# A change to a kernel

A Trainium2 kernel in raw Bass. Each change is traced through the code before it is run; then its result is given, and at the end why.

## The inputs

From the reference program:

~~~python
kernel_name = 'mk_flamingo_gated_d1_seqx_r8_ec5a22'
~~~

The reference program's inputs, by name, type and shape:

~~~text
x: float32 [8, 128, 512]
ctx_4096: float32 [8, 128, 512]
pos_BxS2: int32 [8, 128]
mask_BxSxS2_ik0: int32 [8, 128, 128]
g_xattn: float32 [1]
g_ffn: float32 [1]
L0_xattn_Wq: float32 [512, 4096]
L0_xattn_Wk: float32 [512, 1024]
L0_xattn_Wv: float32 [512, 1024]
L0_xattn_Wo: float32 [4096, 512]
L0_ffn_gate_w: float32 [513, 3]
L0_ffn_gate_b: float32 [3]
L0_ffn_w1: float32 [3, 512, 512]
L0_ffn_b1: float32 [3, 512]
L0_ffn_w2: float32 [3, 512, 512]
L0_ffn_b2: float32 [3, 512]
~~~

## The kernel

This version passes the check below. Parts that the changes do not touch are left out, as marked.

~~~python
from contextlib import ExitStack
import concourse.bass as bass
from concourse import mybir
ALU = mybir.AluOpType
ACT = mybir.ActivationFunctionType
AX = mybir.AxisListType
F32 = mybir.dt.float32
F32R = mybir.dt.float32r
I32 = mybir.dt.int32
P = 128
B = 8
E = 512
EC = E // P
H, KVH, D = 32, 8, 128
HG = H // KVH
GH = KVH // HG
HALF = D // 2
MAX_POS = 512
NX = 3
VISION = int(P * 0.3)
SCALE = float(D) ** -0.5
MASKED = -2.0 ** 100
LN_EPS = 1e-5
UNITS = KVH * B
NROW = 4
NW = 4
NKV = 4
NST = 3
BH = B // 2
LAG_S, LAG_P, LAG_Y = 5, 6, 7
TILE_ORDER = "KKVKVKV" * 4 + "VVVV"
TILES_A = 28
VALUES_IN = (1, 2, 3, 4)
VALUES_AT = (2, 3, 4, 5)
KV_FIRST = 3
KV_AT = 3
FILL = LAG_S
LN_AT = (9, 11, 13, 16)
X_AT = 20
PIECES = 2 * EC
W_PER = 2 * EC
W_B = 4 * EC
W_C = W_B + KVH * W_PER
W_A = W_B + EC
AHEAD = 2
W_DVE = 2 * EC
EXPERT_ORDER = ((0, 0), (0, 1), (1, 0), (0, 2), (1, 2), (1, 1), (0, 0))
W_END = W_C + len(EXPERT_ORDER) * EC
FIRST = [(hf, e, f) for hf in range(2) for e in ((0, 1, 2), (2, 1, 0))[hf] for f in range(EC)]
SECOND = [(hf, slot, k) for hf in range(2) for slot in ((0, 1), (1, 0))[hf] for k in range(BH)]
def build(nc, x, ctx_in, pos, mask, g_xattn, g_ffn, Wq, Wk, Wv, Wo, gate_w, gate_b, w1, b1, w2, b2,
          rope_rows, k_scratch, v_scratch, out):
    with ExitStack() as stack:
        def sb(name, shape, dt=F32):
            return stack.enter_context(nc.sbuf_tensor(name, shape, dt))
        def bank(name):
            return stack.enter_context(nc.psum_tensor(name, [P, 512], F32))
        def sem(name):
            return stack.enter_context(nc.semaphore(name))
        xT = [sb(f"xT_{s}", [P, B, EC, P], F32R) for s in ("hi", "lo")]
        big = sb("big", [P, 6, 2, EC * 512], F32R)
        wraw = sb("wraw", [P, NW, 512])
        split = sb("split", [P, NST, 2, 512], F32R)
        kv = sb("kv", [P, NKV, 4, P], F32R)
        xacc = sb("xacc", [P, B, E])
# ... lines 66 to 81 left out
        mhalf = sb("mhalf", [P, B])
        nmax = sb("nmax", [P, 2, HG])
        psums = sb("psums", [P, 2, HG])
        prec = sb("prec", [P, 2, HG])
        gw = sb("gw", [P, EC, 4])
        gws = sb("gws", [P, EC, 2 * 4], F32R)
        fold = sb("fold", [2 * 4, 4])
        gwm = sb("gwm", [P, 2, NX])
        b1c = sb("b1c", [P, NX, EC])
        absum = sb("absum", [P, B])
        coef = sb("coef", [P, B, NX])
        pick_row = sb("pick_row", [P, 2 * B], I32)
        qbank = [bank("q0"), bank("q1")]
        sbanks = stack.enter_context(nc.psum_tensor("s", [P, 1024], F32))
        sbank, tbank = sbanks[:, 0:512], sbanks[:, 512:1024]
        score_parts = sbanks[:, :].rearrange("p (h m k) -> p h m k", h=HG, m=2)
        pbank = bank("pt")
        obank = bank("o")
        ybank = [bank("y0"), bank("y1")]
        rope_bank = [tbank, ybank[1]]
        trans = [pbank, obank]
        c_in = [sem(f"c_in{k}") for k in range(NROW)]
        c_hi, c_lo = sem("c_hi"), sem("c_lo")
        x_in = [sem(f"x_in{b}") for b in range(B)]
        small_in = sem("small_in")
        pos_in = sem("pos_in")
        mask_in = sem("mask_in")
        w_in = [sem(f"w_in{k}") for k in range(NW)]
        w_hi, w_lo = sem("w_hi"), sem("w_lo")
        pool_const, ident_ok = sem("pool_const"), sem("ident_ok")
        pos_step, pos_ok = sem("pos_step"), sem("pos_ok")
        rope_in = [sem(f"rope_in{k}") for k in range(2)]
        rope_t, rope_ok = sem("rope_t"), sem("rope_ok")
        limit_ok = sem("limit_ok")
        gates_ok = sem("gates_ok")
        ln_step, ln_var, ln_rstd, ln_row = sem("ln_step"), sem("ln_var"), sem("ln_rstd"), sem("ln_row")
        ln_nmr, h_nmr = sem("ln_nmr"), sem("h_nmr")
        row_t, row_hi, row_lo = sem("row_t"), sem("row_hi"), sem("row_lo")
        k_proj, k_rot, k_roped = sem("k_proj"), sem("k_rot"), sem("k_roped")
        v_proj = sem("v_proj")
        u_hi, u_lo = sem("u_hi"), sem("u_lo")
        stored = [sem(f"stored{k}") for k in range(NST)]
        kv_in = [sem(f"kv_in{k}") for k in range(NKV)]
        q_proj, q_rot, q_roped = sem("q_proj"), sem("q_rot"), sem("q_roped")
# ... lines 126 to 146 left out
        def block_of(n, s):
            return big[:, n, s, :].rearrange("p (c n) -> p c n", c=EC)
        wa = [[block_of(n, s) for s in range(2)] for n in (0, 1)]
        wb = [[block_of(n, s) for s in range(2)] for n in (2, 3)]
        w1_at = [[block_of(n, s) for s in range(2)] for n in (0, 1, 0)]
        w2_at = [[block_of(n, s) for s in range(2)] for n in (2, 3, 4)]
        w2_all = big[:, 2:2 + NX, :, :]
        cT = [[big[:, 4 + half, s, :].rearrange("p (b c t) -> p b c t", b=BH, c=EC) for half in range(2)]
              for s in range(2)]
# ... lines 156 to 171 left out
        for half in range(GH):
# ... lines 173 to 175 left out
        def w_target(n):
            if n < W_B:
                half, kind, c = n // (2 * EC), n // EC % 2, n % EC
                return (wa, wb)[kind][half], c
            kind, c = (n - W_B) // EC % 2, n % EC
            return (wa, wb)[kind][(n - W_B) // W_PER % 2], c
        def piece(s, k):
            half, c = k // EC, k % EC
            return cT[s][half][:, :, c, :]
        def staged(k):
            return rows[:, k % NROW, :].rearrange("p (b t) -> p b t", b=BH)
        def heads(ap):
            return ap.rearrange("p (h k) -> p h k", h=HG)
        PASSES = ((0, 0), (0, 1), (1, 0))
        def project(pe, bank_, stationary, moving, ready=None):
            for c in range(EC):
                if ready is not None:
                    ready(c)
                for n, (s, m) in enumerate(PASSES):
                    mm = pe.matmul(bank_[:, :], stationary(s, c), moving(m, c),
                                   start=(c == 0 and n == 0), stop=(c == EC - 1 and n == 2))
            return mm
        def project_tile(pe, bank_, weights, h, source, half, ready=None):
            for c in range(EC):
                if ready is not None:
                    ready(c)
                for n, (s, m) in enumerate(PASSES):
                    mm = pe.matmul(bank_[:, :].rearrange("p (b t) -> p b t", b=BH),
                                   weights[s][:, c, h * P:(h + 1) * P],
                                   source[m][:, half * BH:(half + 1) * BH, c, :],
                                   start=(c == 0 and n == 0), stop=(c == EC - 1 and n == 2))
            return mm
        def q_lo_count(j, b, g):
            return j + (BH - (b - LAG_S) % BH)
        def groups(eng, unit):
            for b in range(B):
                unit(0, 0, b, b, False)
            with eng.Fori(1, KVH - 2, 2) as g:
                for par in (1, 0):
                    for b in range(B):
                        unit(g + (1 - par), par, b, B, False)
            for b in range(B):
                unit(KVH - 1, 1, b, B, False)
            for b in range(LAG_Y):
                unit(KVH, 0, b, B, True)
        def lagged(par, b, lag):
            return (par if b >= lag else 1 - par), (b - lag) % B
        def tile_a(m):
            keys = TILE_ORDER[m] == "K"
            n = TILE_ORDER[:m].count(TILE_ORDER[m])
            return keys, n // B, n % B, n
        def tile_after(keys, n):
            return [m for m in range(4 * B) if tile_a(m)[0] == keys and tile_a(m)[3] == n][0] + 1
        def slot_a(m):
            slots = [k % NST for k in range(4 * B - 1)] + [0]
            return slots[m], slots[:m].count(slots[m])
        def stored_all(slot, until):
            return 16 * [slot_a(m)[0] for m in range(until)].count(slot)
        def roped_k(n):
            return (roped, scores)[n % 2]
        def q_split(s, g_half, h):
            return big[:, 4 + g_half % 2, s, h * 512:(h + 1) * 512]
        def h_bank(hb):
            return qbank[hb % 2] if hb < BH else (sbank, tbank)[hb % 2]
        gate_bank = [pbank[0:8, :], obank[0:8, :]]
        gate_rows = [rot[0:8, hf, :] for hf in range(2)]
        def is_last(g, b):
            return isinstance(g, int) and g == KVH - 1
        def bcast(row, n):
            return row.rearrange("(a n) -> a n", a=1).to_broadcast([P, n])
        def store(sp, m):
            keys, half, k, _ = tile_a(m)
            slot, _ = slot_a(m)
            sp.wait_ge(u_lo, m + 1)
            if keys:
                dst = k_scratch[half * HG + k % HG, k // HG]
            else:
                dst = v_scratch[k, :, :, half * 512:(half + 1) * 512]
            sp.dma_start(dst, split[:, slot, :, :].bitcast(F32)).then_inc(stored[slot], 16)
        def load_kv(sp, slot, g, b):
            sp.dma_start(kv[:, slot, 0:2, :].bitcast(F32), k_scratch[g, b // BH, :, :, b % BH * P:(b % BH + 1) * P]
                         ).then_inc(kv_in[slot], 16)
            sp.dma_start(kv[:, slot, 2:4, :].bitcast(F32), v_scratch[b, :, :, bass.ds(g * P, P)]
                         ).then_inc(kv_in[slot], 16)
        def expert_matrix(n):
            return EXPERT_ORDER[(n - W_C) // EC], (n - W_C) % EC
        def expert_chunk(n):
            (layer, e), k = expert_matrix(n)
            return (w1, w2)[layer][e, k * P:(k + 1) * P, :]
        def expert_target(n):
            (layer, e), k = expert_matrix(n)
            return (w1_at, w2_at)[layer][e], k
        block = stack.enter_context(nc.Block())
        @block.sync
        def _(sp):
            def w_load(n, src):
                if n >= NW:
                    sp.wait_ge(w_lo, n - NW + 1)
                return sp.dma_start(wraw[:, n % NW, :], src)
            sp.dma_start(posi[:, :], pos.rearrange("b s -> s b"), allow_slow_non_contiguous=True
                         ).then_inc(pos_in, 16)
            def c_load(k):
                if k >= NROW:
                    sp.wait_ge(c_lo, k - NROW + 1)
                sp.dma_start(rows[:, k % NROW, :], ctx_in[k // EC, k % EC]).then_inc(c_in[k % NROW], 16)
# ... lines 281 to 312 left out
            store(sp, TILES_A - 1)
            def unit(g, par, b, past, drain):
                i = g * B + b
                if not drain and past >= EC:
# ... lines 317 to 320 left out
                    elif is_last(g, b):
                        src = w1[0, (b - EC) * P:(b - EC + 1) * P, :]
                    else:
                        src = Wq[(b - EC) * P:(b - EC + 1) * P, bass.ds(g * 512 + 512, 512)]
                    sp.dma_start(wraw[:, b % NW, :], src).then_inc(w_in[b % NW], 16)
                elif drain:
                    n = W_A + KVH * W_PER + b
                    w_load(n, expert_chunk(n)).then_inc(w_in[n % NW], 16)
                if past == KV_AT:
                    for k in range(NST):
                        sp.wait_ge(stored[k], stored_all(k, TILES_A))
                    for u in range(KV_FIRST):
                        load_kv(sp, u, 0, u)
                if past >= LAG_S + KV_FIRST and (not drain or b < LAG_S):
                    _, bj = lagged(par, b, LAG_S)
                    gj = g if b >= LAG_S else g - 1
                    if past - LAG_S >= NKV or past == B:
                        if not (isinstance(g, int) and i - LAG_S < NKV):
                            sp.wait_ge(o_done, i - LAG_S - NKV + 1 + (b == 0))
                    load_kv(sp, bj % NKV, gj, bj)
                if past in VALUES_AT:
                    store(sp, TILES_A + VALUES_AT.index(past))
                if past == B and b == 0:
                    for k in range(NST):
                        sp.wait_ge(stored[k], stored_all(k, 4 * B))
            groups(sp, unit)
            sp.wait_ge(q_rot, UNITS)
            for e in range(NX):
                sp.dma_start(b2row[e], bcast(b2[e], E)).then_inc(b2_in, 16)
            for n in range(W_A + KVH * W_PER + LAG_Y, W_END):
                w_load(n, expert_chunk(n)).then_inc(w_in[n % NW], 16)
            for b in range(B):
                sp.wait_ge(f_acc, SECOND.index((b // BH, (1, 0)[b // BH], b % BH)) + 1)
                sp.dma_start(out[b], xacc[:, b, :]).then_inc(out_done, 16)
            sp.wait_ge(out_done, 16 * B)
        @block.tensor
        def _(pe):
            def transpose4(bank_, src, done):
                for c in range(4):
                    mm = pe.transpose(bank_[:, c * P:(c + 1) * P], src(c), ident[:, :])
                mm.then_inc(done, 1)
            def row_transpose(t):
                pe.wait_ge(ln_row, t + 1)
                if t >= 2:
                    pe.wait_ge(row_lo, t - 1)
                transpose4(trans[t % 2], lambda c: rows[:, t % NROW, c * P:(c + 1) * P], row_t)
            def rope_transpose(k):
                pe.wait_ge(rope_in[k // 2], 16 * BH)
                if k >= 2:
                    pe.wait_ge(rope_ok, k - 1)
                src = rope_rows_sb[k // 2]
                transpose4(rope_bank[k % 2], lambda c: src[:, 2 * (k % 2) + c // 2, c % 2 * P:(c % 2 + 1) * P], rope_t)
            pe.wait_ge(ident_ok, 2)
            def chunk_ready(first, pieces):
                def wait(c):
                    if pieces is not None:
                        pe.wait_ge(c_lo, pieces + c + 1)
                    if first is not None:
                        pe.wait_ge(w_lo, first + c + 1)
                return wait
            def value_tile(n, ready=None):
                if n >= 2:
                    pe.wait_ge(u_lo, tile_after(False, n - 2))
                if n == 1:
                    pe.wait_ge(rope_ok, 4)
                project(pe, ybank[n % 2], lambda s, c: cT[s][n % B // BH][:, n % BH, c, :],
                        lambda s, c: wb[n // B][s][:, c, :], ready=ready).then_inc(v_proj, 1)
            for m in range(TILES_A):
                keys, half, k, n = tile_a(m)
                first = (2 * half + (not keys)) * EC
                ready = None
                if n == 0:
                    ready = chunk_ready(first, 0 if keys else None)
                elif keys and n == HG:
                    ready = chunk_ready(None, EC)
                elif k == 0:
                    pe.wait_ge(w_lo, first + EC)
                if keys:
                    if n >= 2:
                        pe.wait_ge(k_rot, n - 1)
                    project_tile(pe, qbank[n % 2], wa[half], k % HG, [c[k // HG] for c in cT], 0, ready=ready).then_inc(k_proj, 1)
                    if n == 0:
                        rope_transpose(0)
                        rope_transpose(1)
                else:
                    if n == BH:
                        pe.wait_ge(c_lo, PIECES)
                    value_tile(n, ready)
                    if n == 0:
                        rope_transpose(2)
                        rope_transpose(3)
                if m >= X_AT:
                    row_transpose(m - X_AT)
            def unit(g, par, b, past, drain):
                i = g * B + b
                def has(lag):
                    return past >= lag and (not drain or b < lag)
                if has(LAG_S):
                    _, bs = lagged(par, b, LAG_S)
                    pe.wait_ge(q_lo, q_lo_count(i - LAG_S, b, g))
                    pe.wait_ge(kv_in[bs % NKV], (g * 2 + ((b - LAG_S) // NKV + 1)) * 32)
                    if past >= LAG_S + 1:
                        pe.wait_ge(s_sum, i - LAG_S)
                    for h in range(HG):
                        q = [q_split(s, bs // BH, h)[:, bs % BH * P:(bs % BH + 1) * P] for s in range(2)]
                        pe.matmul(sbanks[:, 2 * h * P:(2 * h + 2) * P], q[0],
                                  kv[:, bs % NKV, 0:2, :].rearrange("p m k -> p (m k)"), start=True, stop=False)
                        mm = pe.matmul(sbanks[:, 2 * h * P:(2 * h + 1) * P], q[1], kv[:, bs % NKV, 0, :],
                                       start=False, stop=True)
                    mm.then_inc(s_done, 1)
                if has(LAG_P):
                    pe.wait_ge(p_norm, i - LAG_P + 1)
                    if past >= LAG_P + 1:
                        pe.wait_ge(p_lo, i - LAG_P)
                    transpose4(pbank, lambda c: prob[:, 1, c * P:(c + 1) * P], p_t)
                if has(0):
                    if b == 0:
                        pe.wait_ge(w_lo, g * W_PER + (W_B + EC))
                    if past == 0:
                        pe.wait_ge(row_lo, BH)
                    if past == BH:
                        pe.wait_ge(row_lo, B)
                    if past >= 2:
                        pe.wait_ge(q_rot, i - 1)
                    else:
                        pe.wait_ge(k_rot, 2 * B - 1 + past)
                if has(0):
                    project_tile(pe, qbank[b % 2], wa[par], b % HG, xT, b // BH).then_inc(q_proj, 1)
                if past in VALUES_IN:
                    value_tile(2 * B - len(VALUES_IN) + VALUES_IN.index(past))
                if drain and b == LAG_Y - 1:
                    gate_products(0)
                    first_layer(1)
                if not drain and past == LAG_Y:
                    pe.wait_ge(u_lo, 4 * B - 1)
                if has(LAG_Y):
                    p3, b3 = lagged(par, b, LAG_Y)
                    pe.wait_ge(o_lo, i - LAG_Y + 1)
                    if b3 == 0:
                        pe.wait_ge(w_lo, g * W_PER + (W_B + W_PER))
                    if not (isinstance(g, int) and i - LAG_Y < 2):
                        pe.wait_ge(y_acc, i - LAG_Y - 1 + (b == 0))
                    project(pe, ybank[b3 % 2], lambda s, c: split[:, 2, s, c * P:(c + 1) * P],
                            lambda s, c: wb[p3][s][:, c, :]).then_inc(y_done, 1)
                if not drain and past == LAG_Y:
                    pe.wait_ge(u_lo, 4 * B)
                if has(LAG_P):
                    _, bs = lagged(par, b, LAG_P)
                    pe.wait_ge(p_lo, i - LAG_P + 1)
                    if past >= LAG_P + 1:
                        pe.wait_ge(o_lo, i - LAG_P)
                    for n, (s, m) in enumerate(PASSES):
                        mm = pe.matmul(obank[:, :], kv[:, bs % NKV, 2 + s, :], split[:, 1, m, :],
                                       start=(n == 0), stop=(n == 2))
                    mm.then_inc(o_done, 1)
                if drain and b >= 1:
                    h_transpose(b - 1)
                if drain and b == LAG_Y - 2:
                    first_layer(0)
            def h_transpose(hb):
                pe.wait_ge(h_row, hb + 1)
                if hb == 0:
                    pe.wait_ge(q_rot, UNITS)
                elif hb == BH:
                    pe.wait_ge(s_sum, UNITS)
                if hb % BH >= 2:
                    pe.wait_ge(h_lo, hb - 1)
                transpose4(h_bank(hb), lambda c: rows[:, hb % NROW, c * P:(c + 1) * P], h_t)
            def gate_products(hf):
                if hf == 0:
                    pe.wait_ge(gw_lo, 1)
                    pe.wait_ge(p_lo, UNITS)
                else:
                    pe.wait_ge(o_lo, UNITS)
                pe.wait_ge(h_lo, (hf + 1) * BH)
                for c in range(EC):
                    for m in range(2):
                        mm = pe.matmul(gate_bank[hf][:, :].rearrange("p (b t) -> p b t", b=BH), gws[:, c, :],
                                       xT[m][:, hf * BH:(hf + 1) * BH, c, :],
                                       start=(c == 0 and m == 0), stop=(c == EC - 1 and m == 1))
                mm.then_inc(gate_mm, 1)
            def first_layer(l):
                hf, e, f = FIRST[l]
                if f == 0:
                    pe.wait_ge(w_lo, (W_C + EC, W_C + 2 * EC, W_C + 4 * EC, 0, 0, W_END)[l // EC])
                if l == 0:
                    pe.wait_ge(h_lo, BH)
                if l == NX * EC:
                    pe.wait_ge(h_lo, B)
                if l < 2:
                    pe.wait_ge(q_rot, UNITS)
                else:
                    pe.wait_ge(f_act, l - 1)
                project_tile(pe, qbank[l % 2], w1_at[e], f, xT, hf).then_inc(f1, 1)
            groups(pe, unit)
            second_bank = [ybank[0], ybank[1], pbank, obank]
# ... lines 517 to 534 left out
            def router():
                pe.wait_ge(fold_ok, 1)
                pe.wait_ge(gate_in, 2)
                pe.wait_ge(s_sum, UNITS)
                for b in range(B):
                    pe.matmul(sbank[:, 4 * b:4 * b + 4], gate_rows[b // BH][:, b % BH * P:(b % BH + 1) * P],
                              fold[:, :], start=True, stop=True)
                pe.wait_ge(h_abs, B)
                for k in range(2):
                    mm = pe.matmul(sbank[:, 64 + B * k:64 + B * (k + 1)], sel[:, k, :], absum[:, :],
                                   start=True, stop=True)
                mm.then_inc(route_mm, 1)
            def token0():
                pe.wait_ge(tok0_in, 1)
                pe.matmul(sbank[:, 128:128 + B * NX], sel[:, 2, :], score.rearrange("p b e -> p (b e)"),
                          start=True, stop=True).then_inc(tok0_mm, 1)
# ... lines 551 to 570 left out
        def _(act):
            def w_split_hi(n, k, dst):
                act.wait_ge(w_in[k], (n // NW + 1) * 16)
                act.activation(dst, wraw[:, k, :], ACT.Copy).then_inc(w_hi, 1)
            def norm_row(which, b):
                if which == 0:
                    act.wait_ge(ln_nmr, 1)
                    if b < NROW:
                        act.wait_ge(c_lo, PIECES - NROW + b + 1)
                    else:
                        act.wait_ge(row_t, b - NROW + 1)
                else:
                    act.wait_ge(h_nmr, b + 1)
                    if b >= NROW:
                        act.wait_ge(h_t, b - NROW + 1)
                    else:
                        act.wait_ge(row_t, B)
                act.activation(rows[:, b % NROW, :], xacc[:, b, :], ACT.Identity, bias=nmr[:, which, b:b + 1],
                               scale=rstd[:, which, b:b + 1]).then_inc((ln_row, h_row)[which], 1)
            def row_hi_(t):
                act.wait_ge(row_t, t + 1)
                act.activation(xT[0][:, t, :, :].rearrange("p c t -> p (c t)"), trans[t % 2][:, :], ACT.Copy
                               ).then_inc(row_hi, 1)
            def c_hi_(k):
                act.wait_ge(c_in[k % NROW], 16 * (k // NROW + 1))
                act.activation(piece(0, k), staged(k), ACT.Copy).then_inc(c_hi, 1)
            def tile_hi(m):
                keys, half, k, n = tile_a(m)
                slot, before = slot_a(m)
                if before:
                    act.wait_ge(stored[slot], 16 * before)
                if keys:
                    act.wait_ge(k_roped, n + 1)
                    act.activation(split[:, slot, 0, :], roped_k(n)[:, :], ACT.Copy, scale=SCALE).then_inc(u_hi, 1)
                else:
                    act.wait_ge(v_proj, n + 1)
                    act.activation(split[:, slot, 0, :], ybank[n % 2][:, :], ACT.Copy).then_inc(u_hi, 1)
            def rope_copy(k):
                act.wait_ge(rope_t, k + 1)
                act.activation(rope[:, :, 2 * k:2 * k + 2, :],
                               rope_bank[k % 2][:, :].rearrange("p (b c t) -> p c b t", b=2, c=2), ACT.Copy
                               ).then_inc(rope_ok, 1)
            def w_hi_to(n):
                buf, c = w_target(n)
                w_split_hi(n, n % NW, buf[0][:, c, :])
            for k in range(EC):
                c_hi_(k)
                w_hi_to(k)
            rope_copy(0)
            rope_copy(1)
            for n in range(EC, W_DVE):
                w_hi_to(n)
            for m in range(TILES_A):
                keys, _, _, n = tile_a(m)
                if 1 <= m <= EC:
                    c_hi_(EC + m - 1)
                if m >= X_AT:
                    row_hi_(m - X_AT)
                    if m - X_AT + 2 < B:
                        norm_row(0, m - X_AT + 2)
                if m < 2 * EC:
                    w_hi_to(W_DVE + m)
                if 14 <= m < 14 + EC:
                    if m == 14:
                        act.wait_ge(k_proj, B)
                    w_hi_to(W_B + m - 14)
                if m == 3 * B:
                    act.wait_ge(small_in, 16 * 8)
                    act.activation(gates[:, :], gates[:, :], ACT.Tanh).then_inc(gates_ok, 1)
                    act.activation(gws[:, :, 0:4], gw[:, :, :], ACT.Copy).then_inc(gw_hi, 1)
                if m == 2:
                    rope_copy(2)
                    rope_copy(3)
                if m == X_AT - 1:
                    norm_row(0, 0)
                    norm_row(0, 1)
                if m >= 1 and tile_a(m - 1)[0]:
                    tile_hi(m - 1)
                if not keys:
                    tile_hi(m)
            def unit(g, par, b, past, drain):
                i = g * B + b
                def has(lag):
                    return past >= lag and (not drain or b < lag)
                if past == LAG_P:
                    for k in (1, 2):
                        act.wait_ge(stored[k], stored_all(k, 4 * B))
                if past in VALUES_AT:
                    tile_hi(TILES_A + VALUES_AT.index(past))
                if has(LAG_Y):
                    act.wait_ge(o_done, i - LAG_Y + 1)
                    if not (isinstance(g, int) and i - LAG_Y < 1):
                        act.wait_ge(y_done, i - LAG_Y)
                    act.activation(split[:, 2, 0, :], obank[:, :], ACT.Copy).then_inc(o_hi, 1)
                if not drain:
                    if b == 0 and past >= B:
                        act.wait_ge(y_done, g * B - B + 1)
                    if b == EC:
                        if past >= B:
                            act.wait_ge(q_proj, g * B)
                        else:
                            act.wait_ge(k_proj, 2 * B)
                    buf = wb[par] if b < EC else wa[1 - par]
                    act.wait_ge(w_in[b % NW], (g * 2 + ((W_A + b) // NW + 1)) * 16)
                    act.activation(buf[0][:, b % EC, :], wraw[:, b % NW, :], ACT.Copy).then_inc(w_hi, 1)
                else:
                    w_expert_hi(W_A + KVH * W_PER + b)
                if has(1):
                    _, bq = lagged(par, b, 1)
                    act.wait_ge(q_roped, i)
                    if past >= B:
                        act.wait_ge(s_done, s_done_before(i - 1, bq))
                    act.activation(q_split(0, bq // BH, bq % HG), roped[:, :], ACT.Copy).then_inc(q_hi, 1)
                if has(LAG_P):
                    act.wait_ge(p_t, i - LAG_P + 1)
                    if past >= LAG_P + 1:
                        act.wait_ge(o_done, i - LAG_P)
                    act.activation(split[:, 1, 0, :], pbank[:, :], ACT.Copy).then_inc(p_hi, 1)
                if has(LAG_S):
                    act.wait_ge(s_max, i - LAG_S + 1)
# ... lines 691 to 708 left out
            def s_done_before(t, bq):
                return t - bq % BH - BH + (bq == B - 1)
# ... lines 711 to 725 left out
            def gate_copy(hf):
                act.wait_ge(gate_mm, hf + 1)
                act.activation(gate_rows[hf], gate_bank[hf], ACT.Copy).then_inc(gate_in, 1)
            def sum_abs(hb):
                if hb >= 1:
                    act.wait_ge(h_abs, hb)
                act.wait_ge(h_row, hb + 1)
                act.activation(unread, rows[:, hb % NROW, :], ACT.Abs, accum_out=absum[:, hb:hb + 1]
                               ).then_inc(h_abs, 1)
            def h_hi_(hb):
                act.wait_ge(h_t, hb + 1)
                act.activation(xT[0][:, hb, :, :].rearrange("p c t -> p (c t)"), h_bank(hb)[:, :], ACT.Copy
                               ).then_inc(h_hi, 1)
# ... lines 739 to 760 left out
            def keep_hi_(k):
                hf, f = k // EC, k % EC
                if k == 0:
                    act.wait_ge(s_done, UNITS)
                if k == EC:
                    act.wait_ge(f2, 2 * BH)
                act.wait_ge(f_keep, k + 1)
                act.activation(picked[hf][0][:, f, :], kept[f], ACT.Copy).then_inc(keep_hi, 1)
            def pick_hi_(k):
                hf, f = k // EC, k % EC
                if k == 0:
                    act.wait_ge(o_done, UNITS)
                act.wait_ge(f_pick, k + 1)
                act.activation(picked[1 - hf][0][:, f, :], rot[:, f % 2, :], ACT.Copy).then_inc(pick_hi, 1)
            groups(act, unit)
            n = W_A + KVH * W_PER + LAG_Y
# ... lines 777 to 831 left out
        def _(pool):
# ... lines 833 to 851 left out
            def w_split_lo(n, buf, c):
                pool.wait_ge(w_hi, n + 1)
                pool.tensor_tensor(buf[1][:, c, :], wraw[:, n % NW, :], buf[0][:, c, :].bitcast(F32), ALU.subtract
                                   ).then_inc(w_lo, 1)
            def w_expert_lo(n):
                w_split_lo(n, *expert_target(n))
            pool.wait_ge(w_lo, W_DVE)
            for m in range(TILES_A):
                keys, half, k, n = tile_a(m)
                if keys:
                    pool.wait_ge(k_rot, n + 1)
                    if n >= 2:
                        pool.wait_ge(u_lo, tile_after(True, n - 2))
                    pool.tensor_tensor(roped_k(n)[:, :], rot[:, 0, :], rot[:, 1, :], ALU.add).then_inc(k_roped, 1)
                if m < 2 * EC:
# ... lines 867 to 869 left out
                if m == LN_AT[-1]:
                    pool.wait_ge(ln_var, 1)
                    pool.tensor_tensor(rstd[:, 0, :], rstd[:, 0, :], mhalf[:, :], ALU.pow).then_inc(ln_rstd, 1)
            def unit(g, par, b, past, drain):
                i = g * B + b
                def has(lag):
                    return past >= lag and (not drain or b < lag)
                def weight_lo():
                    buf = wb[par] if b < EC else wa[1 - par]
                    pool.wait_ge(w_hi, g * W_PER + (W_A + b + 1))
                    pool.tensor_tensor(buf[1][:, b % EC, :], wraw[:, b % NW, :],
                                       buf[0][:, b % EC, :].bitcast(F32), ALU.subtract).then_inc(w_lo, 1)
                if has(1):
# ... lines 883 to 890 left out
                    pool.tensor_tensor(q_split(1, bq // BH, bq % HG), roped[:, :],
                                       q_split(0, bq // BH, bq % HG).bitcast(F32), ALU.subtract).then_inc(q_lo, 1)
                if past <= FILL:
                    weight_lo()
# ... lines 895 to 897 left out
                if has(LAG_S):
# ... lines 899 to 902 left out
                    pool.tensor_tensor(heads(prob[:, 1, :]), heads(prob[:, 0, :]),
                                       prec[:, turn, :].unsqueeze(2).to_broadcast([P, HG, P]), ALU.mult
                                       ).then_inc(p_norm, 1)
                if drain:
                    if b == LAG_Y - 1:
                        h_pow(B - 1)
            def h_pow(hb):
                pool.wait_ge(h_var, hb + 1)
                pool.tensor_tensor(rstd[:, 1, hb:hb + 1], rstd[:, 1, hb:hb + 1], mhalf[:, 0:1], ALU.pow
                                   ).then_inc(h_rstd, 1)
            def pick_lo_(k):
                hf, f = k // EC, k % EC
                x = picked[1 - hf]
                pool.wait_ge(pick_hi, k + 1)
                pool.tensor_tensor(x[1][:, f, :], rot[:, f % 2, :], x[0][:, f, :].bitcast(F32),
                                   ALU.subtract).then_inc(pick_lo, 1)
            groups(pool, unit)
            n = W_A + KVH * W_PER + LAG_Y
            for j in range(9):
                w_expert_lo(n + j)
# ... lines 923 to 930 left out
        def _(dve):
            def subtract_hi(dst, src, hi, done):
                dve.tensor_tensor(dst, src, hi.bitcast(F32), ALU.subtract).then_inc(done, 1)
            def row_lo_(t):
                dve.wait_ge(row_hi, t + 1)
                subtract_hi(xT[1][:, t, :, :].rearrange("p c t -> p (c t)"), trans[t % 2][:, :],
                            xT[0][:, t, :, :].rearrange("p c t -> p (c t)"), row_lo)
            def c_lo_(k):
                dve.wait_ge(c_hi, k + 1)
                subtract_hi(piece(1, k), staged(k), piece(0, k), c_lo)
            def tile_lo(m):
                keys, half, k, n = tile_a(m)
                dve.wait_ge(u_hi, m + 1)
                slot, _ = slot_a(m)
                hi, lo = split[:, slot, 0, :], split[:, slot, 1, :]
                if keys:
                    dve.scalar_tensor_tensor(out=lo, in0=roped_k(n)[:, :], scalar=SCALE, in1=hi.bitcast(F32),
                                             op0=ALU.mult, op1=ALU.subtract).then_inc(u_lo, 1)
                else:
                    subtract_hi(lo, ybank[n % 2][:, :], hi, u_lo)
            def rotate(bank_, half, done):
                def table(k, a, z):
                    return rope[a:z, k, half * BH:(half + 1) * BH, :].rearrange("p b t -> p (b t)")
                dve.tensor_tensor(rot[:, 0, :], bank_[:, :], table(0, 0, D), ALU.mult)
                dve.tensor_tensor(rot[0:HALF, 1, :], bank_[HALF:D, :], table(1, HALF, D), ALU.mult)
                dve.tensor_tensor(rot[HALF:D, 1, :], bank_[0:HALF, :], table(1, 0, HALF), ALU.mult
                                  ).then_inc(done, 1)
            dve.wait_ge(pos_in, 16)
            dve.tensor_copy(posf[:, 0, :], posi[:, :]).then_inc(pos_step, 1)
            dve.wait_ge(pos_step, 1)
            dve.tensor_scalar(posf[:, 1, :], posf[:, 0, :], 0.0, float(MAX_POS), ALU.is_lt, ALU.mult
                              ).then_inc(pos_step, 1)
            dve.wait_ge(pos_step, 2)
            dve.tensor_tensor(posf[:, 2, :], posf[:, 0, :], posf[:, 1, :], ALU.add).then_inc(pos_step, 1)
            dve.wait_ge(pos_step, 3)
            dve.tensor_scalar(posi[:, :], posf[:, 2, :], 0.0, float(MAX_POS - 1), ALU.max, ALU.min
                              ).then_inc(pos_ok, 1)
            def w_lo_(n):
                buf, c = w_target(n)
                dve.wait_ge(w_hi, n + 1)
                subtract_hi(buf[1][:, c, :], wraw[:, n % NW, :], buf[0][:, c, :], w_lo)
            for k in range(EC):
                c_lo_(k)
                w_lo_(k)
            for n in range(EC, W_DVE):
                w_lo_(n)
            for m in range(TILES_A):
                keys, half, k, n = tile_a(m)
                if keys:
                    if n == 0:
                        dve.wait_ge(rope_ok, 2)
                        dve.wait_ge(rope_t, 2)
                    else:
                        dve.wait_ge(k_roped, n)
                    if n == HG:
                        dve.wait_ge(rope_ok, 4)
                    dve.wait_ge(k_proj, n + 1)
                    rotate(qbank[n % 2], k // HG, k_rot)
                if 1 <= m <= EC:
                    c_lo_(EC + m - 1)
                if m >= 1:
                    tile_lo(m - 1)
                if m in LN_AT:
                    for t in (2 * LN_AT.index(m), 2 * LN_AT.index(m) + 1):
                        dve.wait_ge(x_in[t], 16)
                        dve.bn_stats(bn[:, 0, t, :], xacc[:, t, :]).then_inc(ln_step, 1)
                        dve.wait_ge(ln_step, 2 * t + 1)
                        dve.bn_aggr(mv[:, 0, t, :], bn[:, 0, t, :]).then_inc(ln_step, 1)
                if m == LN_AT[-1]:
                    dve.wait_ge(ln_step, 2 * B)
                    dve.tensor_scalar(rstd[:, 0, :], mv[:, 0, :, 1], LN_EPS, None, ALU.add).then_inc(ln_var, 1)
                if m == X_AT - 2:
                    dve.wait_ge(ln_rstd, 1)
                    dve.scalar_tensor_tensor(out=nmr[:, 0, :], in0=mv[:, 0, :, 0], scalar=-1.0,
                                             in1=rstd[:, 0, :], op0=ALU.mult, op1=ALU.mult).then_inc(ln_nmr, 1)
                    dve.wait_ge(mask_in, 16)
                    dve.tensor_scalar(limit[:, :, :], limit[:, :, :].bitcast(I32), 0.0, MASKED, ALU.is_equal,
                                      ALU.mult).then_inc(limit_ok, 1)
                if m >= X_AT:
                    row_lo_(m - X_AT)
                if m == 3 * B + 1:
                    dve.wait_ge(gw_hi, 1)
                    subtract_hi(gws[:, :, 4:8], gw[:, :, :], gws[:, :, 0:4], gw_lo)
                    dve.wait_ge(ident_ok, 2)
                    dve.tensor_tensor(fold[:, :], ident[0:8, 0:4], ident[0:8, 4:8], ALU.add).then_inc(fold_ok, 1)
            dve.wait_ge(gates_ok, 1)
            dve.wait_ge(limit_ok, 1)
            dve.wait_ge(k_roped, 2 * B)
            def unit(g, par, b, past, drain):
                i = g * B + b
                def has(lag):
                    return past >= lag and (not drain or b < lag)
                if has(1):
                    _, bq = lagged(par, b, 1)
                    dve.wait_ge(q_proj, i)
                    if past >= 2:
                        dve.wait_ge(q_roped, i - 1)
                    rotate(qbank[bq % 2], bq // BH, q_rot)
                    if past == 1:
                        tile_lo(TILES_A - 1)
                        dve.wait_ge(u_lo, TILES_A)
                    if past <= FILL:
                        dve.wait_ge(q_rot, i)
# ... lines 1034 to 1036 left out
                if has(LAG_Y):
                    dve.wait_ge(o_hi, i - LAG_Y + 1)
                    subtract_hi(split[:, 2, 1, :], obank[:, :], split[:, 2, 0, :], o_lo)
                if past in VALUES_AT:
# ... lines 1041 to 1053 left out
                if has(LAG_P):
                    dve.wait_ge(p_hi, i - LAG_P + 1)
                    subtract_hi(split[:, 1, 1, :], pbank[:, :], split[:, 1, 0, :], p_lo)
                if drain:
# ... lines 1058 to 1066 left out
                if has(LAG_Y):
                    b3 = (b - LAG_Y) % B
                    dve.wait_ge(y_done, i - LAG_Y + 1)
                    dve.scalar_tensor_tensor(out=xacc[:, b3, :], in0=ybank[b3 % 2][:, :], scalar=gates[:, 0:1],
                                             in1=xacc[:, b3, :], op0=ALU.mult, op1=ALU.add).then_inc(y_acc, 1)
                if drain and b >= 2:
                    h_lo_(b - 2)
            def h_lo_(hb):
                dve.wait_ge(h_hi, hb + 1)
                subtract_hi(xT[1][:, hb, :, :].rearrange("p c t -> p (c t)"), h_bank(hb)[:, :],
                            xT[0][:, hb, :, :].rearrange("p c t -> p (c t)"), h_lo)
            def h_stats(hb):
                dve.wait_ge(y_acc, UNITS - B + hb + 1)
                dve.bn_stats(bn[:, 1, hb, :], xacc[:, hb, :]).then_inc(h_step, 1)
                dve.wait_ge(h_step, 2 * hb + 1)
                dve.bn_aggr(mv[:, 1, hb, :], bn[:, 1, hb, :]).then_inc(h_step, 1)
                dve.wait_ge(h_step, 2 * hb + 2)
                dve.tensor_scalar(rstd[:, 1, hb:hb + 1], mv[:, 1, hb, 1:2], LN_EPS, None, ALU.add
                                  ).then_inc(h_var, 1)
            def h_neg_mean(hb):
                dve.wait_ge(h_rstd, hb + 1)
                dve.scalar_tensor_tensor(out=nmr[:, 1, hb:hb + 1], in0=mv[:, 1, hb, 0:1], scalar=-1.0,
                                         in1=rstd[:, 1, hb:hb + 1], op0=ALU.mult, op1=ALU.mult).then_inc(h_nmr, 1)
# ... lines 1090 to 1096 left out
            def then(ins):
                ins.then_inc(route_step, 1)
                steps[0] += 1
            def settle():
                dve.wait_ge(route_step, steps[0])
            def tt(o, a, b_, op):
                then(dve.tensor_tensor(o, a, b_, op))
            def ts(o, a, s1, s2, op0, op1=ALU.bypass):
                then(dve.tensor_scalar(o, a, s1, s2, op0, op1) if s2 is not None
                     else dve.tensor_scalar(o, a, s1, None, op0))
            def over_e(ap):
                return ap.unsqueeze(2).to_broadcast([P, B, NX])
            def over_b(ap):
                return ap.unsqueeze(1).to_broadcast([P, B, NX])
# ... lines 1111 to 1156 left out
            then(dve.tensor_copy(pick_row[:, 0:B], out_of[:, 0, :]))
            dve.tensor_scalar(pick_row[:, B:2 * B], in_it[:, 1, :], 1.0, None, ALU.add).then_inc(picks_ok, 1)
            settle()
            def mask_of(slot, hf):
                return masks[:, slot, hf * BH:(hf + 1) * BH].unsqueeze(2).to_broadcast([P, BH, P])
            def by_batch(ap):
                return ap.rearrange("p (b t) -> p b t", b=BH)
            def keep(k):
                hf, f = k // EC, k % EC
                dve.wait_ge(f_act, hf * NX * EC + EC + f + 1)
                dve.copy_predicated(by_batch(kept[f]), mask_of(hf, hf), by_batch(rows[:, f, :])).then_inc(f_keep, 1)
            def keep_lo_(k):
                hf, f = k // EC, k % EC
                dve.wait_ge(keep_hi, k + 1)
                subtract_hi(picked[hf][1][:, f, :], kept[f], picked[hf][0][:, f, :], keep_lo)
            def pick(k):
                hf, f = k // EC, k % EC
                dve.wait_ge(f_act, hf * NX * EC + 2 * EC + f + 1)
                dve.copy_predicated(by_batch(rot[:, f % 2, :]), mask_of(1 - hf, hf), by_batch(rows[:, f, :])
                                    ).then_inc(f_pick, 1)
# ... lines 1177 to 1217 left out
            def bias(b):
                for e in range(NX):
                    if e >= 1:
                        dve.wait_ge(f_bias, b * NX + e)
                    dve.scalar_tensor_tensor(out=xacc[:, b, :], in0=b2row[e], scalar=coef[:, b, e:e + 1],
                                             in1=xacc[:, b, :], op0=ALU.mult, op1=ALU.add).then_inc(f_bias, 1)
            def add_slot(u):
                hf, slot, k = SECOND[u]
                b = hf * BH + k
                if u % B >= BH:
                    dve.wait_ge(f_acc, u - BH + 1)
                else:
                    dve.wait_ge(f_bias, (b + 1) * NX)
                dve.wait_ge(f2, u + 1)
                dve.scalar_tensor_tensor(out=xacc[:, b, :], in0=(ybank[0], ybank[1], pbank, obank)[u % 4][:, :],
                                         scalar=weight[:, slot, b:b + 1], in1=xacc[:, b, :], op0=ALU.mult, op1=ALU.add
                                         ).then_inc(f_acc, 1)
# ... lines 1235 to 1246 left out
_INS = ["x", "ctx_4096", "pos_BxS2", "mask_BxSxS2_ik0", "g_xattn", "g_ffn", "L0_xattn_Wq", "L0_xattn_Wk",
        "L0_xattn_Wv", "L0_xattn_Wo", "L0_ffn_gate_w", "L0_ffn_gate_b", "L0_ffn_w1", "L0_ffn_b1",
        "L0_ffn_w2", "L0_ffn_b2"]
def kernel(**inputs):
# ... lines 1251 to 1255 left out
    for name in _INS:
# ... lines 1257 to 1261 left out
        args.append(nc.dram_tensor(f"in_{name}", a.shape, mybir.dt.from_np(a.dtype), kind="ExternalInput").ap())
# ... lines 1263 to 1269 left out
    args[1] = nc.dram_tensor("ctx_t", context.shape, F32, kind="ExternalInput").ap()
    rope_rows = nc.dram_tensor("rope_rows", table.shape, F32, kind="ExternalInput").ap()
    k_scratch = nc.dram_tensor("k_scratch", (KVH, 2, P, 2, BH * P), F32, kind="Internal").ap()
    v_scratch = nc.dram_tensor("v_scratch", (B, P, 2, KVH * P), F32, kind="Internal").ap()
    out = nc.dram_tensor("out", (B, P, E), F32, kind="ExternalOutput").ap()
# ... lines 1275 to 1278 left out
~~~

## The check

Each version is built for the chip and then run in the instruction-level simulator with its race detector on. The run must end, and the outputs must be finite and agree with the reference within bounds. A version can fail by a data race, a semaphore race, a deadlock, NaN or inf, wrong values, a read of memory that it has not written, or a refusal by the build. The simulator fills memory that was never written with NaN and refuses most reads of bytes that still belong to an earlier tile.

## Change 1, to the kernel above

~~~diff
--- before.py
+++ after.py
@@ -28,15 +28,17 @@
 NST = 3
 BH = B // 2
 LAG_S, LAG_P, LAG_Y = 5, 6, 7
-TILE_ORDER = "KKVKVKV" * 4 + "VVVV"
-TILES_A = 28
-VALUES_IN = (1, 2, 3, 4)
-VALUES_AT = (2, 3, 4, 5)
+TILE_ORDER = "KKVKVKV" * 2 + "KKVKVK" * 2 + "VVVVVV"
+TILES_A = 26
+VALUES_IN = (1, 2, 3, 4, 5, 6)
+VALUES_AT = (2, 3, 4, 5, 6, 7)
+KEYS_WIDE = (4, 10)
+VALUES_WIDE = 10
 KV_FIRST = 3
 KV_AT = 3
 FILL = LAG_S
-LN_AT = (9, 11, 13, 16)
-X_AT = 20
+LN_AT = (8, 10, 12, 14)
+X_AT = 18
 PIECES = 2 * EC
 W_PER = 2 * EC
 W_B = 4 * EC
@@ -98,8 +100,14 @@
         pbank = bank("pt")
         obank = bank("o")
         ybank = [bank("y0"), bank("y1")]
-        rope_bank = [tbank, ybank[1]]
+        rope_bank = [pbank, obank]
         trans = [pbank, obank]
+        def key_bank(n):
+            return [pbank, obank, qbank[0], qbank[1]][n % 4] if KEYS_WIDE[0] <= n < KEYS_WIDE[1] else qbank[n % 2]
+        def value_bank(n):
+            return (ybank + [sbank, tbank])[n % 4] if n < VALUES_WIDE else ybank[n % 2]
+        def bank_user(bank_at, n):
+            return max([k for k in range(n) if bank_at(k) is bank_at(n)], default=None)
         c_in = [sem(f"c_in{k}") for k in range(NROW)]
         c_hi, c_lo = sem("c_hi"), sem("c_lo")
         x_in = [sem(f"x_in{b}") for b in range(B)]
@@ -227,7 +235,7 @@
         def tile_after(keys, n):
             return [m for m in range(4 * B) if tile_a(m)[0] == keys and tile_a(m)[3] == n][0] + 1
         def slot_a(m):
-            slots = [k % NST for k in range(4 * B - 1)] + [0]
+            slots = [k % NST for k in range(4 * B - 2)] + [0, 0]
             return slots[m], slots[:m].count(slots[m])
         def stored_all(slot, until):
             return 16 * [slot_a(m)[0] for m in range(until)].count(slot)
@@ -363,6 +371,8 @@
                 pe.wait_ge(ln_row, t + 1)
                 if t >= 2:
                     pe.wait_ge(row_lo, t - 1)
+                else:
+                    pe.wait_ge(k_rot, KEYS_WIDE[1])
                 transpose4(trans[t % 2], lambda c: rows[:, t % NROW, c * P:(c + 1) * P], row_t)
             def rope_transpose(k):
                 pe.wait_ge(rope_in[k // 2], 16 * BH)
@@ -379,11 +389,9 @@
                         pe.wait_ge(w_lo, first + c + 1)
                 return wait
             def value_tile(n, ready=None):
-                if n >= 2:
-                    pe.wait_ge(u_lo, tile_after(False, n - 2))
-                if n == 1:
-                    pe.wait_ge(rope_ok, 4)
-                project(pe, ybank[n % 2], lambda s, c: cT[s][n % B // BH][:, n % BH, c, :],
+                if bank_user(value_bank, n) is not None:
+                    pe.wait_ge(u_lo, tile_after(False, bank_user(value_bank, n)))
+                project(pe, value_bank(n), lambda s, c: cT[s][n % B // BH][:, n % BH, c, :],
                         lambda s, c: wb[n // B][s][:, c, :], ready=ready).then_inc(v_proj, 1)
             for m in range(TILES_A):
                 keys, half, k, n = tile_a(m)
@@ -396,9 +404,11 @@
                 elif k == 0:
                     pe.wait_ge(w_lo, first + EC)
                 if keys:
-                    if n >= 2:
-                        pe.wait_ge(k_rot, n - 1)
-                    project_tile(pe, qbank[n % 2], wa[half], k % HG, [c[k // HG] for c in cT], 0, ready=ready).then_inc(k_proj, 1)
+                    if bank_user(key_bank, n) is not None:
+                        pe.wait_ge(k_rot, bank_user(key_bank, n) + 1)
+                    if n == KEYS_WIDE[0]:
+                        pe.wait_ge(rope_ok, 4)
+                    project_tile(pe, key_bank(n), wa[half], k % HG, [c[k // HG] for c in cT], 0, ready=ready).then_inc(k_proj, 1)
                     if n == 0:
                         rope_transpose(0)
                         rope_transpose(1)
@@ -428,11 +438,13 @@
                         mm = pe.matmul(sbanks[:, 2 * h * P:(2 * h + 1) * P], q[1], kv[:, bs % NKV, 0, :],
                                        start=False, stop=True)
                     mm.then_inc(s_done, 1)
-                if has(LAG_P):
+                def transpose_probabilities():
                     pe.wait_ge(p_norm, i - LAG_P + 1)
                     if past >= LAG_P + 1:
                         pe.wait_ge(p_lo, i - LAG_P)
                     transpose4(pbank, lambda c: prob[:, 1, c * P:(c + 1) * P], p_t)
+                if has(LAG_P) and past != LAG_P:
+                    transpose_probabilities()
                 if has(0):
                     if b == 0:
                         pe.wait_ge(w_lo, g * W_PER + (W_B + EC))
@@ -448,10 +460,12 @@
                     project_tile(pe, qbank[b % 2], wa[par], b % HG, xT, b // BH).then_inc(q_proj, 1)
                 if past in VALUES_IN:
                     value_tile(2 * B - len(VALUES_IN) + VALUES_IN.index(past))
+                if past == LAG_P:
+                    transpose_probabilities()
                 if drain and b == LAG_Y - 1:
                     gate_products(0)
                     first_layer(1)
-                if not drain and past == LAG_Y:
+                if past == LAG_Y and not drain:
                     pe.wait_ge(u_lo, 4 * B - 1)
                 if has(LAG_Y):
                     p3, b3 = lagged(par, b, LAG_Y)
@@ -604,7 +618,7 @@
                     act.activation(split[:, slot, 0, :], roped_k(n)[:, :], ACT.Copy, scale=SCALE).then_inc(u_hi, 1)
                 else:
                     act.wait_ge(v_proj, n + 1)
-                    act.activation(split[:, slot, 0, :], ybank[n % 2][:, :], ACT.Copy).then_inc(u_hi, 1)
+                    act.activation(split[:, slot, 0, :], value_bank(n)[:, :], ACT.Copy).then_inc(u_hi, 1)
             def rope_copy(k):
                 act.wait_ge(rope_t, k + 1)
                 act.activation(rope[:, :, 2 * k:2 * k + 2, :],
@@ -947,7 +961,7 @@
                     dve.scalar_tensor_tensor(out=lo, in0=roped_k(n)[:, :], scalar=SCALE, in1=hi.bitcast(F32),
                                              op0=ALU.mult, op1=ALU.subtract).then_inc(u_lo, 1)
                 else:
-                    subtract_hi(lo, ybank[n % 2][:, :], hi, u_lo)
+                    subtract_hi(lo, value_bank(n)[:, :], hi, u_lo)
             def rotate(bank_, half, done):
                 def table(k, a, z):
                     return rope[a:z, k, half * BH:(half + 1) * BH, :].rearrange("p b t -> p (b t)")
@@ -985,7 +999,7 @@
                     if n == HG:
                         dve.wait_ge(rope_ok, 4)
                     dve.wait_ge(k_proj, n + 1)
-                    rotate(qbank[n % 2], k // HG, k_rot)
+                    rotate(key_bank(n), k // HG, k_rot)
                 if 1 <= m <= EC:
                     c_lo_(EC + m - 1)
                 if m >= 1:
~~~

### Trace

1. Hunks in order.
 - Constants: `TILE_ORDER` and `TILES_A` 28 to 26; six late value tiles in `VALUES_IN`/`VALUES_AT`; new `KEYS_WIDE`, `VALUES_WIDE`; earlier `LN_AT`, `X_AT`.
 - Banks: `rope_bank` moves to pbank/obank; `key_bank`, `value_bank`, `bank_user` are new.
 - `slot_a`: the tail of the `split` slots.
 - PE `row_transpose`: new wait on `k_rot`.
 - PE `value_tile` and key tiles: waits follow `bank_user`; `rope_ok` wait moves to key 4.
 - PE unit: first probability transpose moves behind the projection and value tile; one condition reordered.
 - ACT `tile_hi`, DVE `tile_lo`: read `value_bank(n)`. DVE `rotate` reads `key_bank(n)`.

2. Tile order by hand. m=0..13: K0 K1 V0 K2 V1 K3 V2 K4 K5 V3 K6 V4 K7 V5. m=14..25: K8 K9 V6 K10 V7 K11, K12 K13 V8 K14 V9 K15. m=26..31: V10..V15. That is 16 keys and 16 values. Ten values fall below m=26, matching `VALUES_WIDE = 10`. `value_tile(2 * B - len(VALUES_IN) + ...)` gives V10 at past 1 up to V15 at past 6, matching m=26..31. The last tile of phase A is now K15; before it was m=27, a value.

3. Key banks. K0..K3 use q0,q1,q0,q1; K4 pbank, K5 obank, K6 q0, K7 q1, K8 pbank, K9 obank, K10 q0 and so on. Earlier users: K6 waits `k_rot` 3, K8 waits 5, K10 waits 7. K4 has no earlier key user, but the rope transposes used pbank/obank, and `pe.wait_ge(rope_ok, 4)` covers all four copies. K5 follows on the same queue behind that wait. Closed.

4. Row transposes. t=0 runs at m=18 and writes pbank, last held by K8. `pe.wait_ge(k_rot, KEYS_WIDE[1])` is 10, so K8 and K9 have been rotated. X_AT=18 plus 8 rows ends exactly at m=25. Closed.

5. Value banks. V0..V3 use y0,y1,s,t; V4 waits for tile_after(V0)=3; V8 waits on V4, V10 on V8 (`u_lo` 23), V11 on V9. The score matmul at past 5 overwrites both halves of sbanks, last used by V6 (m=16) and V7 (m=18). V10 at past 1 already waited for `u_lo` 23, which passes both in tile order. `sbank` and `tbank` are the same objects on every call, so the `is` test finds them. Each is [P,512], one bank. Closed.

6. Split slots. Old tail: m=30 gives 30%3=0, m=31 gives 0. New tail: m=30 and 31 give 0. The map is identical. m=31 waits for m=30's store through `before`.

7. Is every key tile's high half still issued on ACT? The ACT loop is `for m in range(TILES_A)`, with
 `if m >= 1 and tile_a(m - 1)[0]: tile_hi(m - 1)` and `if not keys: tile_hi(m)`.
 A value is issued in its own iteration, a key one iteration later. First trip: K0 (m=0) is issued at m=1. Middle: K8 (m=14) at m=15. Last trip, m=25: m-1=24 is V9, not a key; m itself is K15, so `not keys` is false. Tile 25 would be issued at m=26, which the loop never reaches.
 The units resume with `tile_hi(TILES_A + VALUES_AT.index(past))`, that is tile 26 at past 2. `tile_hi(25)` is therefore not called in the printed code. Formerly m=27 was a value and closed its own iteration, so no tail call was required.

8. Count `u_hi`. After the loop it is 25 (tiles 0..24). The units add six (26..31): total 31. DVE does run the low half of tile 25: `if past == 1: tile_lo(TILES_A - 1)`, which starts with `dve.wait_ge(u_hi, m + 1)`, so 26. Its last low tile is 31 and needs 32. The total of 31 can never meet that wait. ACT's unit is partly left out (lines 691 to 708), but these sit at its tail after the `has(LAG_S)` wait; no printed line supplies the missing increment.

9. Where does it stop first? At past 1 DVE rotates query 0, then waits for `u_hi` 26 at value 25. ACT's next increment is `tile_hi(26)` at past 2, behind `act.wait_ge(q_roped, i)` with i=1 at past 1. After `tile_lo` DVE has `dve.wait_ge(u_lo, TILES_A)` and, for past up to FILL, `dve.wait_ge(q_rot, i)`; the three lines after it are left out, as are the pool lines, so the issuer of the first `q_roped` is not visible. If DVE issues it there, ACT and DVE wait on each other at once.
 SP's `store(sp, TILES_A - 1)` also waits for `u_lo` 26, which comes only after that DVE wait.

10. If another engine issues `q_roped`, does the run end? ACT may reach `tile_hi(26)` and raise `u_hi` to 26. DVE would then subtract for tile 25 using a stale high half in slot 1, and without ACT's wait for the store of tile 22 in that slot. That would be wrong data and possibly an unordered write against the store DMA. The shift carries on: tile 26 takes 27 and so on until tile 29 asks for 30 and stops. PE would then stop too. So the run cannot finish on either reading.

11. Remaining places. The moved probability transpose at past 6: V15 waits for V13 (`u_lo` 30, DVE past 5), then `p_norm` 1; past reaches 6 only once, in the first group, and the drain uses past=B, so the call is not doubled. ybank[0] holds V14 (m=30), covered by `u_lo` 31 before the first output projection. ACT at past 6 waits for slots 1 and 2, whose last tiles 28 and 29 are stored by SP at past 4 and 5. These orders hold apart from the missing tile.
 LN: `LN_AT[-1]`=14 lies before X_AT-2=16 and norm_row at 17. The gates at m=24 and the fold at m=25 still lie below 26. SP lines 281 to 312 are left out and are not judged.

12. Weighing. The bank remapping is covered by its waits. The fault is the phase boundary: a phase that ends on a key tile drops that key's `tile_hi`, leaving `u_hi` one short. The stop is certain on every schedule; the race or stale value of step 10 needs an unseen issuer of `q_roped` and is only possible. The three lines after DVE's own wait on `q_rot` are the likely place for the first `q_roped`, which puts the stop at past 1. The forecast is a hang of DVE on `u_hi`, with ACT, SP and PE behind it.

Verdict before the run: it deadlocks (chance of passing: 3 in 100).

### Result

The version deadlocked.

~~~text
DeadlockException: Deadlock detected!
simulate(): machine quiescent with 53 timeline(s) still parked — deadlock:
  core 0 I-1202: parked on SemWait { wait: SyncWait { sync_type: semaphore, id: 156, ant_name: Some("q_rot"), wait_mode: sem_ge_imm, wait_value: Some(2), wait_reg: None }, receive_overhead_ns: 29 }
  core 0 I-1220: parked on DeviceAcqu
~~~

## Trying a fix

Steps 7 to 9 found this. `q_rot` stays at 1 because DVE waits at past 1 for `u_hi` 26, while ACT has raised 25; the parked wait for 2 needs DVE's next rotation. The message is cut at I-1220. ACT must issue K15's high half before its units.

~~~diff
--- before.py
+++ after.py
@@ -663,4 +663,5 @@
                 if not keys:
                     tile_hi(m)
+            tile_hi(TILES_A - 1)
             def unit(g, par, b, past, drain):
                 i = g * B + b
~~~

The call raises `u_hi` to 26 before the units, so six later tiles reach 32. It waits for K15's `k_roped` 16 and for tile 22's store, neither of which needs an ACT unit in the printed code. `scores` holds K15 until DVE's low half at past 1. V10 and V11 read context slots that queries 2 and 3 overwrite only after later projections. The left-out SP and DVE lines remain the main risk. Chance of passing: 85 in 100.

The patched version passed the check.

The run confirms that one ACT call after the loop completes the `u_hi` count; the patched version was not run on a chip. It cures the fault and keeps the new order and banks. ACT's first unit splits now stand behind K15's `k_roped` 16. "Before its units" is too strict: a call in a unit before `act.wait_ge(q_roped, i)` at past 1 also precedes that wait. The call is unconditional, so a phase ending on a value would issue twice. That tile 22's store needs no ACT unit was a guess at left-out lines.

## Why change 1 failed

The rule comes from the code: a phase may end on a tile only if its high half is issued in its own trip or by a later call that comes before the next tile's high half and before any ACT wait that needs the missing increment. The first kernel was protected by its order, which ended the phase on a value at m=27, so `if not keys: tile_hi(m)` closed it. A chip would hang too (not run): the missing increment is absent from the program, and the Trainium skill's page "Debugging Trainium Hangs" lists unsatisfiable semaphore waits as a cause.

The trace in hindsight. The forecast of a deadlock was right. Steps 7 and 8 decided it and hold: they ran the last trip and counted the increments. Step 9 has DVE wait for `u_hi` 26 at value 25; the tile it waits for is the key K15, as steps 2 and 7 say. It left the issuer of the first `q_roped` open because lines are left out; the message fits its reading that DVE stops at past 1. Step 10 explored an issuer free of DVE's wait; the message gives no sign of that branch, stale data included. Step 11's claim that V13's low half falls at DVE past 5 rests on left-out lines. The patched version keeps the new bank maps and waits that steps 3 to 5 closed.

To carry over. When a tile order or phase length changes and one engine issues some tiles a trip late, run the last trip of that engine's loop and check that the final tile's increment is issued before the next phase resumes at a later index.
